# Cross-attention MLP and router stage: reordered Tensor engine schedule, activation copies moved to ScalarE, residual add split into halves, early Gelu table load

A Trainium2 kernel in raw Bass, reviewed for correctness before it was run.

## The reference

~~~python
import numpy as np
import jax
import jax.numpy as jnp
def _softmax(x, axis=-1):
    return jax.nn.softmax(x, axis=axis)
def _gelu(x):
    return jax.nn.gelu(x, approximate=True)
def _silu(x):
    return jax.nn.silu(x)
def _sigmoid(x):
    return jax.nn.sigmoid(x)
def _layernorm(x, axis=-1, eps=1e-05):
    m = jnp.mean(x, axis=axis, keepdims=True)
    v = jnp.var(x, axis=axis, keepdims=True)
    return (x - m) / jnp.sqrt(v + eps)
def _scatter_add(tgt, idx, src, axis=0):
    return tgt.at[idx].add(src)
def _segment_sum(src, seg, n):
    return jax.ops.segment_sum(src, seg, n)
kernel_name = 'mk_decoder_preln_d1_seqx_r4_97a4d4'
def setup_inputs(seed: int=0):
    np.random.seed(seed)
    _w = jnp.asarray
    def _rec_inputs():
        import jax
        import jax.numpy as jnp
        _rk = jax.random.key(seed)
        x = -0.0003929 + 0.9999 * jax.random.normal(jax.random.fold_in(_rk, 1), (1, 2048, 256), jnp.float32)
        _lenS = 2048 - jax.random.randint(jax.random.fold_in(_rk, 7), (1,), 0, max(1, 2048 // 4) + 1, jnp.int32)
        _lenS2 = 1601 - jax.random.randint(jax.random.fold_in(_rk, 8), (1,), 0, max(1, 1601 // 4) + 1, jnp.int32)
        _ctx_768P = jax.random.normal(jax.random.fold_in(_rk, 11), (1, 16, 192), jnp.float32)
        _ctx_768c = jax.random.dirichlet(jax.random.fold_in(_rk, 511), 0.3 * jnp.ones((16,), jnp.float32), (1, 1601))
        _ctx_768t = jnp.einsum('bsk,bkd->bsd', _ctx_768c, _ctx_768P)
        _ctx_768t = _ctx_768t * jax.lax.rsqrt(jnp.mean(jnp.square(_ctx_768t)) + 1e-12) * 0.953939
        ctx_768 = -0.00055796 + 0.999787 * (_ctx_768t + 0.3 * jax.random.normal(jax.random.fold_in(_rk, 611), (1, 1601, 192), jnp.float32))
        return (x, ctx_768)
    x, ctx_768 = _rec_inputs()
    def _L0_attn_setup():
        import jax, jax.numpy as jnp
        import numpy as np
        import math
        D_MODEL = 256
        HEAD_DIM = 128
        BATCH, SEQ = (4, 1024)
        key = jax.random.key(seed)
        ks = jax.random.split(key, 10)
        s_in = 1.0 / math.sqrt(D_MODEL)
        s_out = 1.0 / math.sqrt(HEAD_DIM)
        x = jax.random.normal(ks[0], (BATCH, SEQ, D_MODEL), dtype=jnp.float32)
        wavelengths = jnp.arange(1, HEAD_DIM + 1, dtype=jnp.float32) * 2.0 * math.pi / HEAD_DIM
        phase_bias = jnp.zeros((HEAD_DIM,), dtype=jnp.float32)
        Wq = jax.random.uniform(ks[1], (HEAD_DIM, D_MODEL), jnp.float32, -s_in, s_in)
        bq = jax.random.uniform(ks[2], (HEAD_DIM,), jnp.float32, -s_in, s_in)
        Wk = jax.random.uniform(ks[3], (HEAD_DIM, D_MODEL), jnp.float32, -s_in, s_in)
        bk = jax.random.uniform(ks[4], (HEAD_DIM,), jnp.float32, -s_in, s_in)
        Wv = jax.random.uniform(ks[5], (HEAD_DIM, D_MODEL), jnp.float32, -s_in, s_in)
        bv = jax.random.uniform(ks[6], (HEAD_DIM,), jnp.float32, -s_in, s_in)
        Wo = jax.random.uniform(ks[7], (D_MODEL, HEAD_DIM), jnp.float32, -s_out, s_out)
        bo = jax.random.uniform(ks[8], (D_MODEL,), jnp.float32, -s_out, s_out)
        return {'x': x, 'wavelengths': wavelengths, 'phase_bias': phase_bias, 'Wq': Wq, 'bq': bq, 'Wk': Wk, 'bk': bk, 'Wv': Wv, 'bv': bv, 'Wo': Wo, 'bo': bo}
    _L0_attn_all = _L0_attn_setup()
    _L0_attn_in = {k: v for k, v in _L0_attn_all.items() if k in ('wavelengths', 'phase_bias', 'Wq', 'bq', 'Wk', 'bk', 'Wv', 'bv', 'Wo', 'bo')}
    del _L0_attn_all
    def _L0_xattn_setup():
        import jax, jax.numpy as jnp
        import numpy as np
        IMAGE_DIM = 256
        TEXT_DIM = 192
        NUM_HEADS = 16
        HEAD_DIM = IMAGE_DIM // NUM_HEADS
        key = jax.random.key(seed)
        ks = jax.random.split(key, 14)
        B, N, M = (4, 1024, 128)
        s_img = 1.0 / np.sqrt(IMAGE_DIM)
        s_txt = 1.0 / np.sqrt(TEXT_DIM)
        s_ff = 1.0 / np.sqrt(2 * IMAGE_DIM)
        return {'x': jax.random.normal(ks[0], (B, N, IMAGE_DIM), jnp.float32), 'y': jax.random.normal(ks[1], (B, M, TEXT_DIM), jnp.float32), 'Wq': jax.random.normal(ks[2], (IMAGE_DIM, IMAGE_DIM), jnp.float32) * s_img, 'bq': jax.random.normal(ks[3], (IMAGE_DIM,), jnp.float32) * s_img, 'Wk': jax.random.normal(ks[4], (TEXT_DIM, IMAGE_DIM), jnp.float32) * s_txt, 'bk': jax.random.normal(ks[5], (IMAGE_DIM,), jnp.float32) * s_txt, 'Wv': jax.random.normal(ks[6], (TEXT_DIM, IMAGE_DIM), jnp.float32) * s_txt, 'bv': jax.random.normal(ks[7], (IMAGE_DIM,), jnp.float32) * s_txt, 'W1': jax.random.normal(ks[8], (IMAGE_DIM, 2 * IMAGE_DIM), jnp.float32) * s_img, 'b1': jax.random.normal(ks[9], (2 * IMAGE_DIM,), jnp.float32) * s_img, 'W2': jax.random.normal(ks[10], (2 * IMAGE_DIM, IMAGE_DIM), jnp.float32) * s_ff, 'b2': jax.random.normal(ks[11], (IMAGE_DIM,), jnp.float32) * s_ff}
    _L0_xattn_all = _L0_xattn_setup()
    _L0_xattn_in = {k: v for k, v in _L0_xattn_all.items() if k in ('Wq', 'bq', 'Wk', 'bk', 'Wv', 'bv', 'W1', 'b1', 'W2', 'b2')}
    del _L0_xattn_all
    def _L0_ffn_setup():
        import jax, jax.numpy as jnp
        import numpy as np
        B, S, D, F, E = (4, 512, 256, 1024, 8)
        key = jax.random.key(seed)
        ks = jax.random.split(key, 7)
        s1 = 1.0 / np.sqrt(D)
        s2 = 1.0 / np.sqrt(F)
        x = jax.random.normal(ks[0], (B, S, D), dtype=jnp.float32)
        W1 = jax.random.uniform(ks[1], (E, D, F), jnp.float32, -s1, s1)
        b1 = jax.random.uniform(ks[2], (E, F), jnp.float32, -s1, s1)
        W2 = jax.random.uniform(ks[3], (E, F, D), jnp.float32, -s2, s2)
        b2 = jax.random.uniform(ks[4], (E, D), jnp.float32, -s2, s2)
        Wr = jax.random.uniform(ks[5], (D, E), jnp.float32, -s1, s1)
        br = jax.random.uniform(ks[6], (E,), jnp.float32, -s1, s1)
        return {'x': x, 'W1': W1, 'b1': b1, 'W2': W2, 'b2': b2, 'Wr': Wr, 'br': br}
    _L0_ffn_all = _L0_ffn_setup()
    _L0_ffn_in = {k: v for k, v in _L0_ffn_all.items() if k in ('W1', 'b1', 'W2', 'b2', 'Wr', 'br')}
    del _L0_ffn_all
    return {'x': x, 'ctx_768': ctx_768, 'L0_attn_wavelengths': _L0_attn_in['wavelengths'], 'L0_attn_phase_bias': _L0_attn_in['phase_bias'], 'L0_attn_Wq': _L0_attn_in['Wq'], 'L0_attn_bq': _L0_attn_in['bq'], 'L0_attn_Wk': _L0_attn_in['Wk'], 'L0_attn_bk': _L0_attn_in['bk'], 'L0_attn_Wv': _L0_attn_in['Wv'], 'L0_attn_bv': _L0_attn_in['bv'], 'L0_attn_Wo': _L0_attn_in['Wo'], 'L0_attn_bo': _L0_attn_in['bo'], 'L0_xattn_Wq': _L0_xattn_in['Wq'], 'L0_xattn_bq': _L0_xattn_in['bq'], 'L0_xattn_Wk': _L0_xattn_in['Wk'], 'L0_xattn_bk': _L0_xattn_in['bk'], 'L0_xattn_Wv': _L0_xattn_in['Wv'], 'L0_xattn_bv': _L0_xattn_in['bv'], 'L0_xattn_W1': _L0_xattn_in['W1'], 'L0_xattn_b1': _L0_xattn_in['b1'], 'L0_xattn_W2': _L0_xattn_in['W2'], 'L0_xattn_b2': _L0_xattn_in['b2'], 'L0_ffn_W1': _L0_ffn_in['W1'], 'L0_ffn_b1': _L0_ffn_in['b1'], 'L0_ffn_W2': _L0_ffn_in['W2'], 'L0_ffn_b2': _L0_ffn_in['b2'], 'L0_ffn_Wr': _L0_ffn_in['Wr'], 'L0_ffn_br': _L0_ffn_in['br']}
def reference(x, ctx_768, L0_attn_wavelengths, L0_attn_phase_bias, L0_attn_Wq, L0_attn_bq, L0_attn_Wk, L0_attn_bk, L0_attn_Wv, L0_attn_bv, L0_attn_Wo, L0_attn_bo, L0_xattn_Wq, L0_xattn_bq, L0_xattn_Wk, L0_xattn_bk, L0_xattn_Wv, L0_xattn_bv, L0_xattn_W1, L0_xattn_b1, L0_xattn_W2, L0_xattn_b2, L0_ffn_W1, L0_ffn_b1, L0_ffn_W2, L0_ffn_b2, L0_ffn_Wr, L0_ffn_br):
    import jax
    import jax.numpy as jnp
    def _L0_attn_ref(x, wavelengths, phase_bias, Wq, bq, Wk, bk, Wv, bv, Wo, bo):
        import jax, jax.numpy as jnp
        import numpy as np
        import math
        D_MODEL = 256
        HEAD_DIM = 128
        BATCH, SEQ = (4, 1024)
        Q = jnp.einsum('bsd,hd->bsh', x, Wq) + bq
        K = jnp.einsum('bsd,hd->bsh', x, Wk) + bk
        V = jnp.einsum('bsd,hd->bsh', x, Wv) + bv
        inv_w = 1.0 / (wavelengths + 1e-08)
        theta_q = Q * inv_w + phase_bias
        theta_k = K * inv_w + phase_bias
        sim = jnp.einsum('bqh,bkh->bqk', jnp.cos(theta_q), jnp.cos(theta_k)) + jnp.einsum('bqh,bkh->bqk', jnp.sin(theta_q), jnp.sin(theta_k))
        weights = jax.nn.softmax(sim / math.sqrt(HEAD_DIM), axis=-1)
        out = jnp.einsum('bqk,bkh->bqh', weights, V)
        return jnp.einsum('bqh,dh->bqd', out, Wo) + bo
    def _L0_xattn_ref(x, y, Wq, bq, Wk, bk, Wv, bv, W1, b1, W2, b2):
        import jax, jax.numpy as jnp
        import numpy as np
        IMAGE_DIM = 256
        TEXT_DIM = 192
        NUM_HEADS = 16
        HEAD_DIM = IMAGE_DIM // NUM_HEADS
        B, N, _ = x.shape
        M = y.shape[1]
        q = (x @ Wq + bq).reshape(B, N, NUM_HEADS, HEAD_DIM)
        k = (y @ Wk + bk).reshape(B, M, NUM_HEADS, HEAD_DIM)
        v = (y @ Wv + bv).reshape(B, M, NUM_HEADS, HEAD_DIM)
        scale = 1.0 / np.sqrt(HEAD_DIM)
        scores = jnp.einsum('bnhd,bmhd->bhnm', q, k) * scale
        attn = jax.nn.softmax(scores, axis=-1)
        out = jnp.einsum('bhnm,bmhd->bnhd', attn, v).reshape(B, N, IMAGE_DIM)
        h = jax.nn.relu(out @ W1 + b1)
        return h @ W2 + b2
    def _L0_ffn_ref(x, W1, b1, W2, b2, Wr, br):
        import jax, jax.numpy as jnp
        import numpy as np
        B, S, D, F, E = (4, 512, 256, 1024, 8)
        b, s, d = x.shape
        e = Wr.shape[1]
        logits = x @ Wr + br
        idx = jnp.argmax(logits, axis=-1)
        probs = jax.nn.softmax(logits, axis=-1)
        gates = jnp.take_along_axis(probs, idx[..., None], axis=-1)[..., 0]
        xf = x.reshape(-1, d)
        idxf = idx.reshape(-1)
        gf = gates.reshape(-1)
        out = jnp.zeros_like(xf)
        for ei in range(e):
            h = jax.nn.gelu(xf @ W1[ei] + b1[ei], approximate=False)
            y = h @ W2[ei] + b2[ei]
            mask = (idxf == ei).astype(xf.dtype)
            out = out + y * (gf * mask)[:, None]
        return out.reshape(b, s, d)
    x = x + _L0_attn_ref(_layernorm(x, axis=-1), L0_attn_wavelengths, L0_attn_phase_bias, L0_attn_Wq, L0_attn_bq, L0_attn_Wk, L0_attn_bk, L0_attn_Wv, L0_attn_bv, L0_attn_Wo, L0_attn_bo)
    x = x + _L0_xattn_ref(_layernorm(x, axis=-1), ctx_768, L0_xattn_Wq, L0_xattn_bq, L0_xattn_Wk, L0_xattn_bk, L0_xattn_Wv, L0_xattn_bv, L0_xattn_W1, L0_xattn_b1, L0_xattn_W2, L0_xattn_b2)
    x = x + _L0_ffn_ref(_layernorm(x, axis=-1), L0_ffn_W1, L0_ffn_b1, L0_ffn_W2, L0_ffn_b2, L0_ffn_Wr, L0_ffn_br)
    return x
_drawn_inputs = setup_inputs
def setup_inputs(seed=0):
    import zlib
    import numpy as np
    out = dict(_drawn_inputs(seed))
    spreads = {'L0_attn_phase_bias': (0.0, 2.0)}
    factors = {'L0_attn_wavelengths': 8.0,
     'L0_attn_Wq': 8.0,
     'L0_attn_bq': 43.484,
     'L0_attn_Wk': 8.0,
     'L0_attn_bk': 64.0,
     'L0_attn_Wv': 6.613,
     'L0_attn_bv': 2.719,
     'L0_attn_Wo': 2.706,
     'L0_xattn_bq': 5.908,
     'L0_xattn_bk': 64.0,
     'L0_ffn_b1': 8.0,
     'L0_ffn_b2': 8.0,
     'L0_ffn_br': 4.907}
    for name, (base, spread) in spreads.items():
        noise = np.random.default_rng([zlib.crc32(name.encode()), seed]).standard_normal(out[name].shape)
        drawn = base * np.exp(spread * noise) if base else spread * noise
        out[name] = jnp.asarray(drawn.astype(out[name].dtype))
    for name, factor in factors.items():
        out[name] = (out[name] * factor).astype(out[name].dtype)
    return out
~~~

## The kernel before

This version passed the check below.

Parts that the change does not touch are left out, as marked.

~~~python
from contextlib import ExitStack
import math
import concourse.bass as bass
from concourse import mybir
F32 = mybir.dt.float32
BF16 = mybir.dt.bfloat16
F16 = mybir.dt.float16
I32 = mybir.dt.int32
U32 = mybir.dt.uint32
ALU = mybir.AluOpType
ACT = mybir.ActivationFunctionType
AX = mybir.AxisListType
ds = bass.ds
P = 128
T = 2048
D = 256
KD = D // P
NT = T // P
QC = 512
NQ = T // QC
TPC = QC // P
HD = 128
S_PAIRS = NT // 2
M = 1601
YD = 192
YC = YD // 2
NH = 16
DH = D // NH
G = 4
NG = NH // G
MT = -(-M // P)
MLAST = M - (MT - 1) * P
VW = DH + 1
F1 = 512
NF1 = F1 // P
E = 8
F = 1024
NF = F // P
NB = (T + E * (P - 1)) // P
NB_LOOP = 18
NB_TAIL = [[b] for b in range(NB_LOOP, NB)]
KCH = [(0, 400), (400, 400), (800, 400), (1200, 401)]
PARTS_Q = [0, 0, 0, 1, 1, 2]
PARTS_K = [0, 1, 2, 0, 1, 0]
RS = 6 * DH
EPS = 1e-5
TWO_PI = 2.0 * math.pi
C1 = 6.28125
C2 = TWO_PI - C1
MAGIC = 1.5 * 2.0 ** 23
PI_IN = 3.14159250
TAIL_LINKS = 34
LEAST_RECIPROCAL = 1e-30
class Chain:
# ... lines 55 to 64 left out
    def enter(self, i, per):
        self.saved = (self.base + self.n, per)
        self.base, self.n = i * per + (self.base + self.n), 0
    def leave(self, count):
        start, per = self.saved
        assert self.n == per, (self.n, per)
        self.base, self.n = start + count * per, 0
def layer(nc, a, out):
    ctx = ExitStack()
    with ctx:
        def sb(name, shape, dt=F32):
            return ctx.enter_context(nc.sbuf_tensor(name, shape, dt))
        def sem(name):
            return ctx.enter_context(nc.semaphore(name))
        k_parts = nc.dram_tensor("k_parts", [3, D, M], BF16, kind="Internal").ap()
        q_parts = nc.dram_tensor("q_parts", [3, D, T], BF16, kind="Internal").ap()
        b1_parts = nc.dram_tensor("b1_parts", [3, E * F], BF16, kind="Internal").ap()
        x_rows = nc.dram_tensor("x_rows", [T, 2 * D], F32, kind="Internal").ap()
# ... lines 83 to 157 left out
        xn1 = w1e[:, 5120:9216].rearrange("p (t n) -> p t n", n=D)
        xn = pbuf[:, :, :].rearrange("p a (t n) -> p (a t) n", n=D)
        hs = [pbuf[:, b, :] for b in range(2)]
        hT = [pbuf[:, 2 + b, :].rearrange("p (f n) -> p f n", f=NF) for b in range(2)]
# ... lines 162 to 170 left out
        RV = 3072
# ... lines 172 to 182 left out
        bl_f = vbuf[:, 1600:1624]
        revi = sb("revi", [P, E])
        gate = sb("gate", [P, NT])
        top = sb("top", [P, TPC])
        top_all = vbuf[:, 1624:1640]
        rank = sb("rank", [P, NT])
        full = sb("full", [P, NT])
        after = lambda i, n: duo[:, 4096 + 24 * i:4096 + 24 * i + n]
        token_in = after(0, 24).bitcast(U32)
        token_out = after(1, 24).bitcast(U32)
        slot_gate = after(2, 24)
        bl_e = after(3, 24).bitcast(I32)
        gate_b = after(4, 1)
        n_blocks = after(5, 1).bitcast(I32)[0:1, :]
        psum = ctx.enter_context(nc.psum_tensor("psum", [P, 8, 512], F32))
        ld_y = sem("ld_y"); ld_small = sem("ld_small"); ld_x = [sem(f"ld_x{q}") for q in range(NQ)]
        ld_ws = sem("ld_ws"); ld_wqkv = sem("ld_wqkv"); ld_w1e = sem("ld_w1e"); ld_w2e = sem("ld_w2e"); ld_b1e = sem("ld_b1e"); ld_b2e = sem("ld_b2e")
        consts = sem("consts"); late_consts = sem("late_consts")
        dve_own = sem("dve_own"); pool_own = sem("pool_own"); act_own = sem("act_own")
        k_proj = sem("k_proj"); k_evac = sem("k_evac"); k_split = sem("k_split"); k_stored = sem("k_stored")
        v_proj = sem("v_proj"); v_evac = sem("v_evac"); o_clear = sem("o_clear")
        col_ok = sem("col_ok"); xn_ok = sem("xn_ok"); norm_ok = sem("norm_ok"); xn_T = sem("xn_T"); xT_ok = sem("xT_ok")
        qkv_mm = sem("qkv_mm"); th_ok = sem("th_ok"); lo_ok = sem("lo_ok"); abs_ok = sem("abs_ok"); v_ok = sem("v_ok"); ones_ok = sem("ones_ok"); ang_ok = sem("ang_ok"); sc_ok = sem("sc_ok")
        bo_added = sem("bo_added")
        s_mm = sem("s_mm"); s_exp = sem("s_exp"); s_pv = sem("s_pv"); s_acc = sem("s_acc"); o_evac = sem("o_evac")
        acc_ok = sem("acc_ok"); den_mm = sem("den_mm"); aT_ok = sem("aT_ok"); wo_mm = sem("wo_mm"); res_ok = sem("res_ok")
        xn2_ok = sem("xn2_ok"); xn2_T = sem("xn2_T"); x2T_ok = sem("x2T_ok"); q_mm = sem("q_mm"); q_ok = sem("q_ok")
        q_split = sem("q_split"); q_stored = sem("q_stored")
        st_k0 = sem("st_k0"); st_q0 = sem("st_q0"); st_ld = [sem(f"st_ld{g}") for g in range(NG)]
# ... lines 212 to 215 left out
        b2_added = sem("b2_added"); b1_stored = sem("b1_stored")
        f_tr = sem("f_tr"); f_xT = sem("f_xT"); f_h = sem("f_h"); f_relu = sem("f_relu"); f_y = sem("f_y"); f_res = sem("f_res")
        xn3_ok = sem("xn3_ok"); r_tr = sem("r_tr"); r_xT = sem("r_xT"); r_lg = sem("r_lg")
        r_sub = sem("r_sub"); r_exp = sem("r_exp"); r_one = sem("r_one"); r_rank = sem("r_rank"); r_used = sem("r_used"); r_blk = sem("r_blk")
        r_to = sem("r_to"); r_table = sem("r_table"); r_slots = sem("r_slots"); row_st = [sem(f"row_st{q}") for q in range(NQ)]
# ... lines 221 to 225 left out
        BQ, PH, WL, BV = 0, 1, 2, 4
        BK = 3
# ... lines 228 to 233 left out
        def _(sp):
            xv = a["x"].rearrange("b (t p) n -> p (b t) n", p=P)
            for q in range(NQ):
                sp.dma_start(res[:, q * TPC:(q + 1) * TPC, :], xv[:, q * TPC:(q + 1) * TPC, :]).then_inc(ld_x[q], 16)
                if q == 0:
                    sp.dma_start(wqkv, a["wqkv"].rearrange("w (c p) n -> p w c n", c=KD)).then_inc(ld_wqkv, 16)
            def q_stack(g, r, c0, cn, signal):
                sp.dma_start(qst[g][r * DH:(r + 1) * DH, :, c0:c0 + cn],
                             q_parts[PARTS_Q[r], g * G * DH:(g + 1) * G * DH, c0:c0 + cn].rearrange("(h d) t -> d h t", d=DH)
                             ).then_inc(signal, 16)
            for u in range(NQ):
                sp.wait_ge(q_split, u + 1)
# ... lines 246 to 255 left out
            for g in range(1, NG):
                if g == 1:
                    sp.wait_ge(q_mm, 2 * NQ)
                    sp.wait_ge(q_split, NQ)
                if g == 3:
# ... lines 261 to 283 left out
            def tokens(q):
                rows_v = x_rows.rearrange("(t p) n -> p t n", p=P)
                tiles = slice(q * TPC, (q + 1) * TPC)
                sp.wait_ge(xn3_ok, q + 1)
                sp.dma_start(rows_v[:, tiles, 0:D], xn[:, tiles, :]).then_inc(row_st[q], 16)
                sp.dma_start(rows_v[:, tiles, D:2 * D], res[:, tiles, :]).then_inc(row_st[q], 16)
            for e in range(E - 1):
                w2(e)
            for q in range(NQ - 1):
                tokens(q)
            sp.wait_ge(f_tr, KD * NQ)
            sp.wait_ge(b1_stored, 48)
            sp.dma_start(b1p, b1_parts).then_inc(ld_b1e, 16)
            tokens(NQ - 1)
            sp.wait_ge(f_y, NQ)
            w2(E - 1)
            for q in range(NQ):
                sp.wait_ge(row_st[q], 32)
            sp.dma_start(b2e, a["b2"].partition_broadcast(P)).then_inc(ld_b2e, 16)
            sp.wait_ge(ld_b2e, 16)
        @block.gpsimd
        def _(pool):
            ch = Chain(pool, pool_own)
            pool.memset(half_pi[:, :], math.pi / 2).then_inc(consts, 1)
            pool.memset(ones[:, :], 1.0).then_inc(consts, 1)
            pool.memset(ones_b[:, :], 1.0).then_inc(consts, 1)
            ch.inc(pool.memset(ident[:, :], 0.0))
# ... lines 311 to 316 left out
            def low_parts(q):
                for w in range(2):
                    for c, src in ((1, th[q % 2]), (0, tn[q % 2])):
                        pool.wait_ge(sc_ok, 4 * q + 2 * w + 2 - c)
                        pool.tensor_tensor(sc_lo[w][:, c, q * QC:q * QC + QC], src[:, w], sc_hi[w][:, c, q * QC:q * QC + QC],
                                           ALU.subtract).then_inc(lo_ok, 1)
            def add_bo(q):
# ... lines 324 to 340 left out
            ch.link(pool.tensor_tensor(ksum[:, :, 0:1], ksum[:, :, 0:1], ksum[:, :, 1:2], ALU.add))
            ch.link(pool.tensor_scalar(kneg[:, :], ksum[:, :, 0], -1.0 / M, None, ALU.mult))
            for c in range(KD):
                ch.inc(pool.tensor_scalar(kf[:, c], kf[:, c], kneg[:, c:c + 1], None, ALU.add))
            ch.wait()
            pool.wait_ge(xn_T, 2 * NQ)
# ... lines 347 to 375 left out
            def scatter(b, j):
                pool.wait_ge(g_ys, b + 1)
                pool.indirect_dma_start(out=out_rows, out_offset=bass.IndirectOffsetOnAxis(ap=token_out[:, b:b + 1], axis=0),
                                        in_=ys[j], in_offset=None, bounds_check=T - 1, oob_is_err=False).then_inc(g_st[j], 16)
            def gather_next(b, j):
                pool.wait_ge(g_tr, b - 1)
# ... lines 382 to 407 left out
        def _(pe):
# ... lines 409 to 492 left out
            def tail_q(u):
                pe.wait_ge(x2T_ok, 2 * u + 2)
                for c in range(KD):
                    for k in range(KD):
                        mm = pe.matmul(bank(5 + c), wq_x[:, k, c * P:c * P + P], xT[0][:, k, :], start=(k == 0), stop=(k == KD - 1))
                    mm.then_inc(q_mm, 1)
            def self_unit(u):
                for i in range(S_PAIRS):
# ... lines 501 to 572 left out
            def c_turn(u):
                pe.wait_ge(c_evac, u + 1)
                if not (isinstance(u, int) and u == 0):
                    pe.wait_ge(c_xo, u)
                for t in range(TPC):
                    mm = pe.transpose(psum[:, 7, t * P:t * P + P], oT[:, t * P:t * P + P], ident[:, :])
                mm.then_inc(c_tr, 1)
            def cross_unit(u, g, qc, first):
                g_before = g if not isinstance(qc, int) else g - 1
                for t in range(MT):
                    if t == 0 and not first:
                        c_values(u - 1, g_before, MT - 2)
                    c_scores(u, g, qc, t, 0)
                    if t >= 2:
                        c_values(u, g, t - 2)
                    elif t == 1 and not first:
                        c_values(u - 1, g_before, MT - 1)
                    c_scores(u, g, qc, t, 1)
                    if t == 3 and not first:
                        c_turn(u - 1)
            pe.wait_ge(o_clear, 1)
# ... lines 594 to 626 left out
                        for k in range(MT):
                            n = P if k < MT - 1 else MLAST
                            mm = pe.matmul(psum[:, 0, 0:VW], gpT[0:n, k, :], vx[0:n, k, ds(h * VW, VW)], start=(k == 0), stop=(k == MT - 1))
                        mm.then_inc(m_pv, 1)
                pe.wait_ge(m_out, NT * NH + 1)
            def f_turn(q):
                if q == 0:
                    pe.wait_ge(c_exp, 2 * MT * NQ * NG)
                    pe.wait_ge(c_xo, NQ * NG)
                for k in range(KD):
                    if q >= 2:
                        pe.wait_ge(r_xT, 2 * (q - 2) + k + 1)
                    for t in range(TPC):
                        mm = pe.transpose(bank(k)[:, t * P:t * P + P], xo[:, q * TPC + t, k * P:k * P + P], ident[:, :])
                    mm.then_inc(f_tr, 1)
            def f_up(q):
                pe.wait_ge(f_xT, 2 * q + 2)
                for f in range(NF1):
                    i = NF1 * q + f
                    if i >= 3:
                        pe.wait_ge(f_relu, i - 2)
                    for k in range(KD):
                        mm = pe.matmul(bank(2 + i % 3), w1_x[:, k, f * P:f * P + P], xT[q % 2][:, k, :], start=(k == 0), stop=(k == KD - 1))
                    mm.then_inc(f_h, 1)
            def f_down(q):
                pe.wait_ge(f_relu, NF1 * (q + 1))
                if q:
                    pe.wait_ge(f_res, q)
                for t in range(TPC):
                    for f in range(NF1):
                        mm = pe.matmul(psum[:, 6 + t // 2, (t % 2) * D:(t % 2) * D + D], h_x[:, f, t * P:t * P + P], w2_x[:, f, :],
                                       start=(f == 0), stop=(f == NF1 - 1))
                mm.then_inc(f_y, 1)
            def f_router(q):
                pe.wait_ge(xn3_ok, q + 1)
                for k in range(KD):
                    for t in range(TPC):
                        mm = pe.transpose(bank(k)[:, t * P:t * P + P], xn[:, q * TPC + t, k * P:k * P + P], ident[:, :])
                    mm.then_inc(r_tr, 1)
                pe.wait_ge(r_xT, 2 * q + 2)
                if q:
                    pe.wait_ge(r_one, q)
                    if q > 1:
                        pe.wait_ge(r_used, q if q == NQ - 1 else q - 1)
                for t in range(TPC):
                    for k in range(KD):
                        mm = pe.matmul(psum[:, 5, (q * TPC + t) * E:(q * TPC + t + 1) * E], xn3T[:, k, t * P:t * P + P], wr[:, k, :],
                                       start=(k == 0), stop=(k == KD - 1))
                    mm.then_inc(r_lg, 1)
            def f_rank(q):
                pe.wait_ge(r_one, q + 1)
                if q:
                    pe.wait_ge(r_used, q)
                o_q = oneh[:, q * TPC:(q + 1) * TPC, :].rearrange("p t e -> p (t e)")
                pe.matmul(psum[:, 5, P:P + TPC * E], tri[:, :], o_q, start=True, stop=True)
                pe.matmul(psum[:, 5, P + TPC * E:P + 2 * TPC * E], ones[:, :], o_q, start=True, stop=True).then_inc(r_rank, 1)
            for q in range(NQ):
                f_turn(q)
                f_up(q)
                if q:
                    f_router(q - 1)
                if q >= 2:
                    f_rank(q - 2)
                f_down(q)
            f_rank(NQ - 2)
            f_router(NQ - 1)
            f_rank(NQ - 1)
            pe.wait_ge(r_to, 3)
            for t in range(NT):
                mm = pe.matmul(psum[:, 7, 0:72], in_block[:, t, :], to_block[:, t, :, :].rearrange("p w b -> p (w b)"),
                               start=(t == 0), stop=(t == NT - 1))
            mm.then_inc(r_table, 1)
            def expert(b):
                return pe.value_load(bl_e[0:1, ds(b, 1)], min_val=0, max_val=E - 1)
            def g_turn(b, j, half):
                pe.wait_ge(g_ld[j], 16 * (half + 1))
                if not (isinstance(b, int) and b == 0):
                    pe.wait_ge(g_xT, b)
                for k in range(KD):
                    mm = pe.transpose(psum[:, 6, k * P:k * P + P], xg[j][:, k * P:k * P + P], ident[:, :])
                mm.then_inc(g_tr, 1)
            def g_up(b, j):
                e = expert(b)
                pe.wait_ge(g_xT, b + 1)
                if not (isinstance(b, int) and b < 2):
                    pe.wait_ge(g_act, b - 1)
                for n in range(2):
# ... lines 714 to 717 left out
            def g_hidden(b, j):
                pe.wait_ge(g_act, b + 1)
                if not (isinstance(b, int) and b == 0):
                    pe.wait_ge(g_hTa, b)
                    pe.wait_ge(g_hTd, b)
# ... lines 723 to 725 left out
            def g_down(b, j):
                e = expert(b)
                pe.wait_ge(g_hTa, b + 1)
                pe.wait_ge(g_hTd, b + 1)
                if not (isinstance(b, int) and b == 0):
                    pe.wait_ge(g_sum, b)
                for f in range(NF):
# ... lines 733 to 759 left out
        def _(act):
# ... lines 761 to 779 left out
            def x_turned(q):
                for k in range(KD):
                    act.wait_ge(xn_T, 2 * q + k + 1)
                    if q >= 2:
                        act.wait_ge(qkv_mm, 3 * (q - 1))
                    act.copy(xT[q % 2][:, k, :], psum[:, turn_banks[q][k], :]).then_inc(xT_ok, 1)
            def angles(q):
                for w in range(2):
# ... lines 788 to 791 left out
            def sines(q):
                chunk, th_q, tn_q = ds(q * QC, QC), th[q % 2], tn[q % 2]
                for w in range(2):
# ... lines 795 to 799 left out
                    act.activation(th_q[:, w], th_q[:, w], ACT.Sin).then_inc(sc_ok, 1)
                    act.activation(sc_hi[w][:, 0, chunk], tn_q[:, w], ACT.Sin, bias=half_pi[:, 0:1], scale=-1.0).then_inc(act_own, 1)
                    act.wait_ge(act_own, 4 * q + 2 * w + 2)
                    act.activation(tn_q[:, w], tn_q[:, w], ACT.Sin, bias=half_pi[:, 0:1], scale=-1.0).then_inc(sc_ok, 1)
            act.wait_ge(consts, 5)
            def exp_self(u, i):
# ... lines 806 to 816 left out
            def tail_xT(u):
                for k in range(KD):
                    act.wait_ge(xn2_T, 2 * u + k + 1)
                    act.copy(xT[0][:, k, :], psum[:, 6 + k, :]).then_inc(x2T_ok, 1)
            def tail_q(u):
                for c in range(KD):
                    act.wait_ge(q_mm, 2 * u + c + 1)
                    if c == 0 and not (isinstance(u, int) and u == 0):
                        act.wait_ge(q_split, u)
# ... lines 826 to 858 left out
            def cross_value(t):
                n = P if t < MT - 1 else MLAST
                act.wait_ge(v_proj, t + 1)
                act.copy(vx[0:n, t, :].rearrange("p (h w) -> p h w", w=VW)[:, :, 0:DH],
                         psum[0:n, t % 4, 0:D].rearrange("p (h d) -> p h d", d=DH)).then_inc(v_evac, 1)
            for t in range(10):
# ... lines 865 to 869 left out
            def exp_cross(u):
                for i in range(2 * MT):
# ... lines 872 to 874 left out
                    if 2 <= t < MT - 1:
                        act.wait_ge(c_pv, MT * u + t - 1)
                    elif not isinstance(u, int):
                        act.wait_ge(c_pv, MT * u if t == MT - 1 else MT * u - 2 + t)
                    act.activation(p_slot(i)[0:n, :], psum[0:n, 2 * (i % 3):2 * (i % 3) + 2, :].rearrange("p b n -> p (b n)"),
# ... lines 880 to 884 left out
            with act.If(act.value_load(again[0:1, 0:1], min_val=0, max_val=P) > 0):
                with act.Fori(0, NT * NH) as i:
                    act.wait_ge(m_max, i + 1)
                    sc_m = 1.0 / math.sqrt(DH)
                    act.activation(gp[:, 0:1600].rearrange("p (c n) -> p c n", c=4), psum[:, 0:4, 0:400], ACT.Exp,
                                   bias=small[:, 1:2], scale=sc_m).then_inc(m_exp, 1)
                    act.activation(gp[:, 1600:M], psum[:, 3, 400:401], ACT.Exp, bias=small[:, 1:2], scale=sc_m).then_inc(m_exp, 1)
                    act.wait_ge(m_tr, i + 1)
                    act.copy(gpT[:, 0:MT - 1, :], psum[:, 4:7, :].rearrange("p b (k n) -> p (b k) n", n=P)).then_inc(m_pT, 1)
                    act.copy(gpT[0:MLAST, MT - 1, :], psum[0:MLAST, 7, 0:P]).then_inc(m_pT, 1)
            def xn3_turned(q):
                for k in range(KD):
                    act.wait_ge(r_tr, 2 * q + k + 1)
                    if q:
                        act.wait_ge(r_lg, NT // NQ * q)
                    act.copy(xn3T[:, k, :], psum[:, k, :]).then_inc(r_xT, 1)
            for q in range(NQ):
                for f in range(NF1):
                    i = NF1 * q + f
                    act.wait_ge(f_h, i + 1)
                    if q:
                        act.wait_ge(f_y, q)
                    act.activation(h_x[:, f, :], psum[:, 2 + i % 3, :], ACT.Relu, bias=cols[:, XB1 + f:XB1 + f + 1]).then_inc(f_relu, 1)
                if q:
                    xn3_turned(q - 1)
            xn3_turned(NQ - 1)
            act.wait_ge(r_sub, NQ)
            act.wait_ge(f_y, NQ)
            act.activation(probs, l2, ACT.Exp).then_inc(r_exp, 1)
            def rows_turned(b, j):
                act.wait_ge(g_tr, b + 1)
                if not (isinstance(b, int) and b < 2):
                    act.wait_ge(g_h, b - 1)
                act.copy(xgT[j], psum[:, 6, 0:KD * P].rearrange("p (k n) -> p k n", k=KD)).then_inc(g_xT, 1)
            def gelu(b, j):
                act.wait_ge(g_h, b + 1)
                if not (isinstance(b, int) and b < 2):
                    act.wait_ge(g_ht, b - 1)
                act.activation(hs[j], psum[:, 2 * j:2 * j + 2, :].rearrange("p b n -> p (b n)"), ACT.Gelu).then_inc(g_act, 1)
            def hidden_turned(b, j):
                act.wait_ge(g_ht, b + 1)
                if not (isinstance(b, int) and b < 2):
                    act.wait_ge(g_y, b - 1)
                act.copy(hT[j][:, 0:4, :], psum[:, 4, :].rearrange("p (f n) -> p f n", f=4)).then_inc(g_hTa, 1)
            rows_turned(0, 0)
            rows_turned(1, 1)
# ... lines 931 to 943 left out
            filled = act.value_load(n_blocks, min_val=0, max_val=NB)
            for blocks in NB_TAIL:
                with act.If(filled > blocks[0]):
                    for b in blocks:
                        hidden_turned(b, b % 2)
                        if b + 2 < NB:
                            rows_turned(b + 2, b % 2)
                        if b + 1 < NB:
                            gelu(b + 1, (b + 1) % 2)
        @block.vector
        def _(dve):
            ch = Chain(dve, dve_own)
            def norm_stats(src, stats, mv, nv, nt, rstd, count):
                ch.inc(dve.memset(nv, 0.0))
                for t in range(count):
                    ch.inc(dve.bn_stats(stats[:, t, :], src[:, t, :]))
                ch.wait()
                ch.inc(dve.memset(nt, 0.0))
                for t in range(count):
                    ch.inc(dve.bn_aggr(mv[:, t, :], stats[:, t, :]))
                ch.wait()
                ch.link(dve.tensor_scalar(nv, mv[:, :, 1], EPS, None, ALU.add))
                ch.link(dve.tensor_scalar(rstd.bitcast(I32), nv.bitcast(I32), -0.5, float(0x5F3759DF), ALU.mult, ALU.add))
                for _ in range(3):
                    ch.link(dve.tensor_tensor(nt, rstd, rstd, ALU.mult))
                    ch.link(dve.tensor_tensor(nt, nt, nv, ALU.mult))
                    ch.link(dve.tensor_scalar(nt, nt, -0.5, 1.5, ALU.mult, ALU.add))
                    ins = dve.tensor_tensor(rstd, rstd, nt, ALU.mult)
                    if _ < 2:
                        ch.link(ins)
                return ins
            def rsqrt_norm(src, dst, signal):
                ch.link(norm_stats(src, stats, mv, nv[:, :], nt1[:, :], rstd[:, :], TPC))
                for t in range(TPC):
                    ins = dve.tensor_scalar(dst[:, t, :], src[:, t, :], mv[:, t, 0:1], rstd[:, t:t + 1], ALU.subtract, ALU.mult)
                    if t < TPC - 1:
                        ch.inc(ins)
                ins.then_inc(signal, 1)
            dve.memset(vx.rearrange("p t (h w) -> p t h w", w=VW)[:, :, :, DH:VW], 1.0).then_inc(ones_ok, 1)
            dve.memset(rmin[:, :, :], 1.0).then_inc(q_stored, 48)
            def norm1(q):
                dve.wait_ge(ld_x[q], 16)
                rsqrt_norm(res[:, q * TPC:(q + 1) * TPC, :], xn1[:, q * TPC:(q + 1) * TPC, :], xn_ok)
            def angles(q):
                for w in range(2):
                    th_q = th[q % 2][:, w]
                    dve.wait_ge(th_ok, 2 * q + w + 1)
                    ch.link(dve.tensor_scalar(turns, th_q, 1.0 / TWO_PI, MAGIC, ALU.mult, ALU.add))
                    ch.link(dve.tensor_scalar(turns, turns, MAGIC, None, ALU.subtract))
                    ch.link(dve.scalar_tensor_tensor(out=th_q, in0=turns, scalar=-C1, in1=th_q, op0=ALU.mult, op1=ALU.add))
                    ch.link(dve.scalar_tensor_tensor(out=th_q, in0=turns, scalar=-C2, in1=th_q, op0=ALU.mult, op1=ALU.add))
# ... lines 995 to 1000 left out
            dve.wait_ge(ld_small, 64)
            ch.link(dve.tensor_scalar(inv_w[:, 1:2], cols[:, WL:WL + 1], 1e-8, None, ALU.add))
            ch.link(dve.reciprocal(inv_w[:, 0:1], inv_w[:, 1:2]))
            dve.tensor_scalar(bqk[:, 0:1], cols[:, BQ:BQ + 1], inv_w[:, 0:1], cols[:, PH:PH + 1], ALU.mult, ALU.add).then_inc(col_ok, 1)
# ... lines 1005 to 1008 left out
            for q in (2, 3):
                dve.wait_ge(ld_x[q], 16)
            norm_stats(res[:, 2 * TPC:NT, :], stats_late, mv_late, nv_late, nt_late, rstd_late, 2 * TPC).then_inc(norm_ok, 1)
            for q in (1, 2):
                angles(q)
# ... lines 1014 to 1030 left out
            def tail_norm(u):
# ... lines 1032 to 1035 left out
                ch.link(dve.tensor_tensor(aT, o_raw, rden, ALU.mult))
                dve.tensor_scalar(aT, aT, cols[:, BV:BV + 1], None, ALU.add).then_inc(aT_ok, 1)
            def tail_res(u):
                dve.wait_ge(wo_mm, u + 1)
                r = res[:, ds(u * TPC, TPC), :]
                ch.link(dve.tensor_tensor(r.rearrange("p t n -> p (t n)"), r.rearrange("p t n -> p (t n)"),
                                          psum[:, 6:8, :].rearrange("p b n -> p (b n)"), ALU.add))
                rsqrt_norm(r, xn2, xn2_ok)
            def split_q(u):
                dve.wait_ge(q_ok, 2 * u + 2)
# ... lines 1046 to 1095 left out
            ch.link(dve.tensor_reduce(small[:, 1:2], rmin[:, :, :], AX.XY, ALU.min))
            dve.tensor_scalar(small[:, 0:1], small[:, 1:2], LEAST_RECIPROCAL, None, ALU.is_lt).then_inc(bad_ok, 1)
            dve.wait_ge(bad_mm, 1)
            dve.tensor_copy(again[:, :], psum[:, 7, 0:1]).then_inc(flag_ok, 1)
            dve.wait_ge(flag_ok, 1)
            with dve.If(dve.value_load(again[0:1, 0:1], min_val=0, max_val=P) > 0):
                dve.memset(small[:, 0:1], 0.0).then_inc(m_out, 1)
                with dve.Fori(0, NH) as h:
                    with dve.Fori(0, NT) as t:
                        i = h * NT + t
                        dve.wait_ge(m_out, i + 1)
                        dve.wait_ge(m_mm, i + 1)
                        dve.tensor_reduce(small[:, 0:1], psum[:, 0:4, 0:401], AX.XY, ALU.max).then_inc(m_red, 1)
                        dve.wait_ge(m_red, 2 * i + 1)
                        dve.tensor_scalar(small[:, 1:2], small[:, 0:1], -1.0 / math.sqrt(DH), None, ALU.mult).then_inc(m_max, 1)
                        dve.wait_ge(m_pv, i + 1)
                        dve.reciprocal(rden_x[:, 0, 0:1], psum[:, 0, DH:VW]).then_inc(m_red, 1)
                        dve.wait_ge(m_red, 2 * i + 2)
                        dve.scalar_tensor_tensor(out=duo[:, ds(t * D + h * DH, DH)], in0=psum[:, 0, 0:DH], scalar=rden_x[:, 0, 0:1],
                                                 in1=rows[:, ds(D + h * DH, DH)], op0=ALU.mult, op1=ALU.add).then_inc(m_out, 1)
            dve.wait_ge(b2_added, 1)
            def turned(q):
                for k in range(KD):
                    dve.wait_ge(f_tr, 2 * q + k + 1)
                    if q == 0:
                        dve.wait_ge(q_mm, 2 * NQ)
                    dve.tensor_copy(xT[q % 2][:, k, :], psum[:, k, :]).then_inc(f_xT, 1)
            def choose(q):
                tiles = slice(q * TPC, (q + 1) * TPC)
                dve.wait_ge(r_lg, TPC * (q + 1))
                if q:
                    dve.wait_ge(r_rank, q)
                else:
                    dve.wait_ge(late_consts, 5)
                ch.link(dve.tensor_tensor(lg, psum[:, 5, TPC * E * q:TPC * E * (q + 1)].rearrange("p (t e) -> p t e", e=E),
                                          br_b.unsqueeze(1).to_broadcast([P, TPC, E]), ALU.add))
                ch.link(dve.tensor_reduce(lmax, lg, AX.X, ALU.max))
                lmax_b = lmax.unsqueeze(2).to_broadcast([P, TPC, E])
                revi_b = revi[:, :].unsqueeze(1).to_broadcast([P, TPC, E])
# ... lines 1135 to 1139 left out
                dve.wait_ge(r_one, q + 1)
            def place(q):
                tiles = slice(q * TPC, (q + 1) * TPC)
                dve.wait_ge(r_rank, q + 1)
                in_bank = lambda i: psum[:, 5, P + TPC * E * i:P + TPC * E * (i + 1)].rearrange("p (t e) -> p t e", e=E)
                for t in range(TPC):
                    ch.link(dve.tensor_tensor(base[:, q * TPC + t + 1, :], base[:, q * TPC + t, :], in_bank(1)[:, t, :], ALU.add))
# ... lines 1147 to 1150 left out
                ch.link(dve.tensor_scalar(full[:, tiles], rank[:, tiles], 1.0 / P, -0.5 + 0.5 / P, ALU.mult, ALU.add))
                ch.link(dve.tensor_scalar(full[:, tiles], full[:, tiles], MAGIC, None, ALU.add))
                ch.link(dve.tensor_scalar(full[:, tiles], full[:, tiles], MAGIC, None, ALU.subtract))
                ch.link(dve.scalar_tensor_tensor(out=rank[:, tiles], in0=full[:, tiles], scalar=-float(P), in1=rank[:, tiles],
                                                 op0=ALU.mult, op1=ALU.add))
                dve.wait_ge(row_st[q // 2], 32)
                dve.wait_ge(r_tr, 2 * (q // 2) + 2)
                ch.inc(dve.tensor_tensor(in_block[:, tiles, :], lane.unsqueeze(1).to_broadcast([P, TPC, P]),
                                         rank[:, tiles].unsqueeze(2).to_broadcast([P, TPC, P]), ALU.is_equal))
            ch.inc(dve.memset(base[:, 0, :], 0.0))
            for i in range(2):
                ch.inc(dve.memset(cum[i], 0.0))
            turned(0)
            for q in range(NQ):
                dve.wait_ge(f_y, q + 1)
                r = res[:, q * TPC:(q + 1) * TPC, :]
                dve.tensor_tensor(r.rearrange("p t n -> p (t n)"), r.rearrange("p t n -> p (t n)"),
                                  psum[:, 6:8, :].rearrange("p b n -> p (b n)"), ALU.add).then_inc(f_res, 1)
                if q + 1 < NQ:
                    turned(q + 1)
                dve.wait_ge(f_res, q + 1)
                rsqrt_norm(r, xn[:, q * TPC:(q + 1) * TPC, :], xn3_ok)
                if q:
                    choose(q - 1)
                if q >= 2:
                    place(q - 2)
            place(NQ - 2)
            choose(NQ - 1)
            place(NQ - 1)
            e_cols = slice(4, 4 + E)
            ch.link(dve.tensor_scalar(nb, base[:, NT, :], 1.0 / P, 0.5 - 0.5 / P, ALU.mult, ALU.add))
            ch.link(dve.tensor_scalar(nb, nb, MAGIC, None, ALU.add))
            ch.link(dve.tensor_scalar(cum[0][:, e_cols], nb, MAGIC, None, ALU.subtract))
            cc = 0
            for s_ in (1, 2, 4):
                ch.link(dve.tensor_tensor(cum[1 - cc][:, e_cols], cum[cc][:, e_cols], cum[cc][:, 4 - s_:4 - s_ + E], ALU.add))
                cc = 1 - cc
            first_block = cum[cc][:, 3:3 + E].unsqueeze(1).to_broadcast([P, NT, E])
            ch.link(dve.tensor_tensor(prod, oneh, first_block, ALU.mult))
            ch.link(dve.tensor_reduce(top_all, prod, AX.X, ALU.add))
            ch.link(dve.tensor_tensor(full[:, :], full[:, :], top_all, ALU.add))
            per_block = lambda x: x.unsqueeze(2).to_broadcast([P, NT, 24])
            dve.tensor_tensor(to_block[:, :, 2, :], bl_i.unsqueeze(1).to_broadcast([P, NT, 24]), per_block(full[:, :]), ALU.is_equal).then_inc(r_to, 1)
            dve.wait_ge(r_to, 1)
# ... lines 1195 to 1208 left out
            ch.link(dve.tensor_scalar(bl_f, psum[:, 7, 48:72], -1.0, 1.0, ALU.mult, ALU.add))
            ch.link(dve.tensor_scalar(bl_f, bl_f, pad_row, None, ALU.mult))
            ch.link(dve.tensor_tensor(bl_f, bl_f, psum[:, 7, 0:24], ALU.add))
            dve.tensor_copy(token_out, bl_f).then_inc(r_slots, 2)
            def expert(b):
                return dve.value_load(bl_e[0:1, ds(b, 1)], min_val=0, max_val=E - 1)
            def hidden_turned(b, j):
                dve.wait_ge(g_ht, b + 1)
                dve.tensor_copy(hT[j][:, 4:8, :], psum[:, 5, :].rearrange("p (f n) -> p f n", f=4)).then_inc(g_hTd, 1)
            def residuals(b, j, half):
                dve.wait_ge(g_ld[j], 16 * (half + 1))
                dve.tensor_copy(rs[j], xg[j][:, D:2 * D]).then_inc(g_rs, 1)
            def result(b, j, half):
                e = expert(b)
                dve.wait_ge(g_y, b + 1)
                if not (isinstance(b, int) and b < 2):
                    dve.wait_ge(g_st[j], 16 * half)
                dve.tensor_tensor(ys[j], psum[:, 7, 0:D], b2e[:, ds(e * D, D)], ALU.add).then_inc(g_sum, 1)
                dve.tensor_copy(gate_b, slot_gate[:, ds(b, 1)]).then_inc(g_gate, 1)
                dve.wait_ge(g_sum, b + 1)
                dve.wait_ge(g_gate, b + 1)
                dve.wait_ge(g_rs, b + 1)
                dve.scalar_tensor_tensor(out=ys[j], in0=ys[j], scalar=gate_b, in1=rs[j], op0=ALU.mult, op1=ALU.add).then_inc(g_ys, 1)
                dve.wait_ge(g_ys, b + 1)
            residuals(0, 0, 0)
# ... lines 1234 to 1253 left out
def kernel(**inputs):
# ... lines 1255 to 1273 left out
    for name, x in arrays.items():
        x = np.ascontiguousarray(x)
        feeds[f"in_{name}"] = x
        args[name] = nc.dram_tensor(f"in_{name}", x.shape, mybir.dt.from_np(x.dtype), kind="ExternalInput").ap()
    out = nc.dram_tensor("out_0", (1, T, D), F32, kind="ExternalOutput").ap()
# ... lines 1279 to 1282 left out
~~~

## The change

The change shortens the stage between cross attention and the experts. ScalarE now evacuates the `xo` transposes, which frees VectorE, and the next quarter's transposes are issued right after `f_down`. The residual add goes bank by bank, so the norm's first statistics overlap the second half of the down projection. Router logits and ranks are moved to where their inputs are ready, and a one-column Gelu loads its activation table before the experts need it.

~~~diff
--- before.py
+++ after.py
@@ -191,9 +191,9 @@
         token_in = after(0, 24).bitcast(U32)
         token_out = after(1, 24).bitcast(U32)
         slot_gate = after(2, 24)
         bl_e = after(3, 24).bitcast(I32)
-        gate_b = after(4, 1)
+        gate_b, spare = after(4, 1), after(6, 1)
         n_blocks = after(5, 1).bitcast(I32)[0:1, :]
         psum = ctx.enter_context(nc.psum_tensor("psum", [P, 8, 512], F32))
         ld_y = sem("ld_y"); ld_small = sem("ld_small"); ld_x = [sem(f"ld_x{q}") for q in range(NQ)]
         ld_ws = sem("ld_ws"); ld_wqkv = sem("ld_wqkv"); ld_w1e = sem("ld_w1e"); ld_w2e = sem("ld_w2e"); ld_b1e = sem("ld_b1e"); ld_b2e = sem("ld_b2e")
@@ -294,9 +294,9 @@
             sp.wait_ge(f_tr, KD * NQ)
             sp.wait_ge(b1_stored, 48)
             sp.dma_start(b1p, b1_parts).then_inc(ld_b1e, 16)
             tokens(NQ - 1)
-            sp.wait_ge(f_y, NQ)
+            sp.wait_ge(f_y, 2 * NQ)
             w2(E - 1)
             for q in range(NQ):
                 sp.wait_ge(row_st[q], 32)
             sp.dma_start(b2e, a["b2"].partition_broadcast(P)).then_inc(ld_b2e, 16)
@@ -635,8 +635,10 @@
                     pe.wait_ge(c_xo, NQ * NG)
                 for k in range(KD):
                     if q >= 2:
                         pe.wait_ge(r_xT, 2 * (q - 2) + k + 1)
+                    elif q:
+                        pe.wait_ge(f_xT, k + 1)
                     for t in range(TPC):
                         mm = pe.transpose(bank(k)[:, t * P:t * P + P], xo[:, q * TPC + t, k * P:k * P + P], ident[:, :])
                     mm.then_inc(f_tr, 1)
             def f_up(q):
@@ -649,21 +651,25 @@
                         mm = pe.matmul(bank(2 + i % 3), w1_x[:, k, f * P:f * P + P], xT[q % 2][:, k, :], start=(k == 0), stop=(k == KD - 1))
                     mm.then_inc(f_h, 1)
             def f_down(q):
                 pe.wait_ge(f_relu, NF1 * (q + 1))
-                if q:
-                    pe.wait_ge(f_res, q)
                 for t in range(TPC):
+                    if q and t % 2 == 0:
+                        pe.wait_ge(f_res, 2 * (q - 1) + t // 2 + 1)
                     for f in range(NF1):
                         mm = pe.matmul(psum[:, 6 + t // 2, (t % 2) * D:(t % 2) * D + D], h_x[:, f, t * P:t * P + P], w2_x[:, f, :],
                                        start=(f == 0), stop=(f == NF1 - 1))
-                mm.then_inc(f_y, 1)
-            def f_router(q):
+                    if t % 2:
+                        mm.then_inc(f_y, 1)
+                    if q == NQ - 1 and t == 2:
+                        f_rank(NQ - 2)
+            def f_turn3(q):
                 pe.wait_ge(xn3_ok, q + 1)
                 for k in range(KD):
                     for t in range(TPC):
                         mm = pe.transpose(bank(k)[:, t * P:t * P + P], xn[:, q * TPC + t, k * P:k * P + P], ident[:, :])
                     mm.then_inc(r_tr, 1)
+            def f_logits(q):
                 pe.wait_ge(r_xT, 2 * q + 2)
                 if q:
                     pe.wait_ge(r_one, q)
                     if q > 1:
@@ -679,18 +685,25 @@
                     pe.wait_ge(r_used, q)
                 o_q = oneh[:, q * TPC:(q + 1) * TPC, :].rearrange("p t e -> p (t e)")
                 pe.matmul(psum[:, 5, P:P + TPC * E], tri[:, :], o_q, start=True, stop=True)
                 pe.matmul(psum[:, 5, P + TPC * E:P + 2 * TPC * E], ones[:, :], o_q, start=True, stop=True).then_inc(r_rank, 1)
+            f_turn(0)
             for q in range(NQ):
-                f_turn(q)
                 f_up(q)
                 if q:
-                    f_router(q - 1)
-                if q >= 2:
+                    f_turn3(q - 1)
+                if q == NQ - 1:
+                    f_logits(q - 1)
                     f_rank(q - 2)
                 f_down(q)
-            f_rank(NQ - 2)
-            f_router(NQ - 1)
+                if q + 1 < NQ:
+                    f_turn(q + 1)
+                    if q:
+                        f_logits(q - 1)
+                    if q >= 2:
+                        f_rank(q - 2)
+            f_turn3(NQ - 1)
+            f_logits(NQ - 1)
             f_rank(NQ - 1)
             pe.wait_ge(r_to, 3)
             for t in range(NT):
                 mm = pe.matmul(psum[:, 7, 0:72], in_block[:, t, :], to_block[:, t, :, :].rearrange("p w b -> p (w b)"),
@@ -897,21 +910,29 @@
                     act.wait_ge(r_tr, 2 * q + k + 1)
                     if q:
                         act.wait_ge(r_lg, NT // NQ * q)
                     act.copy(xn3T[:, k, :], psum[:, k, :]).then_inc(r_xT, 1)
+            def turned(q):
+                for k in range(KD):
+                    act.wait_ge(f_tr, 2 * q + k + 1)
+                    act.copy(xT[q % 2][:, k, :], psum[:, k, :]).then_inc(f_xT, 1)
+            turned(0)
             for q in range(NQ):
                 for f in range(NF1):
                     i = NF1 * q + f
                     act.wait_ge(f_h, i + 1)
                     if q:
-                        act.wait_ge(f_y, q)
+                        act.wait_ge(f_y, 2 * q)
                     act.activation(h_x[:, f, :], psum[:, 2 + i % 3, :], ACT.Relu, bias=cols[:, XB1 + f:XB1 + f + 1]).then_inc(f_relu, 1)
                 if q:
                     xn3_turned(q - 1)
+                if q + 1 < NQ:
+                    turned(q + 1)
             xn3_turned(NQ - 1)
             act.wait_ge(r_sub, NQ)
-            act.wait_ge(f_y, NQ)
+            act.wait_ge(f_y, 2 * NQ)
             act.activation(probs, l2, ACT.Exp).then_inc(r_exp, 1)
+            act.activation(spare, half_pi[:, :], ACT.Gelu)
             def rows_turned(b, j):
                 act.wait_ge(g_tr, b + 1)
                 if not (isinstance(b, int) and b < 2):
                     act.wait_ge(g_h, b - 1)
@@ -952,11 +973,13 @@
                             gelu(b + 1, (b + 1) % 2)
         @block.vector
         def _(dve):
             ch = Chain(dve, dve_own)
-            def norm_stats(src, stats, mv, nv, nt, rstd, count):
+            def norm_stats(src, stats, mv, nv, nt, rstd, count, before_third=None):
                 ch.inc(dve.memset(nv, 0.0))
                 for t in range(count):
+                    if t == 2 and before_third:
+                        before_third()
                     ch.inc(dve.bn_stats(stats[:, t, :], src[:, t, :]))
                 ch.wait()
                 ch.inc(dve.memset(nt, 0.0))
                 for t in range(count):
@@ -971,10 +994,10 @@
                     ins = dve.tensor_tensor(rstd, rstd, nt, ALU.mult)
                     if _ < 2:
                         ch.link(ins)
                 return ins
-            def rsqrt_norm(src, dst, signal):
-                ch.link(norm_stats(src, stats, mv, nv[:, :], nt1[:, :], rstd[:, :], TPC))
+            def rsqrt_norm(src, dst, signal, before_third=None):
+                ch.link(norm_stats(src, stats, mv, nv[:, :], nt1[:, :], rstd[:, :], TPC, before_third))
                 for t in range(TPC):
                     ins = dve.tensor_scalar(dst[:, t, :], src[:, t, :], mv[:, t, 0:1], rstd[:, t:t + 1], ALU.subtract, ALU.mult)
                     if t < TPC - 1:
                         ch.inc(ins)
@@ -1113,14 +1136,8 @@
                         dve.wait_ge(m_red, 2 * i + 2)
                         dve.scalar_tensor_tensor(out=duo[:, ds(t * D + h * DH, DH)], in0=psum[:, 0, 0:DH], scalar=rden_x[:, 0, 0:1],
                                                  in1=rows[:, ds(D + h * DH, DH)], op0=ALU.mult, op1=ALU.add).then_inc(m_out, 1)
             dve.wait_ge(b2_added, 1)
-            def turned(q):
-                for k in range(KD):
-                    dve.wait_ge(f_tr, 2 * q + k + 1)
-                    if q == 0:
-                        dve.wait_ge(q_mm, 2 * NQ)
-                    dve.tensor_copy(xT[q % 2][:, k, :], psum[:, k, :]).then_inc(f_xT, 1)
             def choose(q):
                 tiles = slice(q * TPC, (q + 1) * TPC)
                 dve.wait_ge(r_lg, TPC * (q + 1))
                 if q:
@@ -1159,23 +1176,25 @@
                                          rank[:, tiles].unsqueeze(2).to_broadcast([P, TPC, P]), ALU.is_equal))
             ch.inc(dve.memset(base[:, 0, :], 0.0))
             for i in range(2):
                 ch.inc(dve.memset(cum[i], 0.0))
-            turned(0)
             for q in range(NQ):
-                dve.wait_ge(f_y, q + 1)
+                if q == NQ - 1:
+                    choose(q - 1)
+                    place(q - 2)
+                    place(q - 1)
                 r = res[:, q * TPC:(q + 1) * TPC, :]
-                dve.tensor_tensor(r.rearrange("p t n -> p (t n)"), r.rearrange("p t n -> p (t n)"),
-                                  psum[:, 6:8, :].rearrange("p b n -> p (b n)"), ALU.add).then_inc(f_res, 1)
-                if q + 1 < NQ:
-                    turned(q + 1)
-                dve.wait_ge(f_res, q + 1)
-                rsqrt_norm(r, xn[:, q * TPC:(q + 1) * TPC, :], xn3_ok)
-                if q:
+                def add(h):
+                    dve.wait_ge(f_y, 2 * q + h + 1)
+                    half = r[:, 2 * h:2 * h + 2, :].rearrange("p t n -> p (t n)")
+                    dve.tensor_tensor(half, half, psum[:, 6 + h, :], ALU.add).then_inc(f_res, 1)
+                    dve.wait_ge(f_res, 2 * q + h + 1)
+                add(0)
+                rsqrt_norm(r, xn[:, q * TPC:(q + 1) * TPC, :], xn3_ok, lambda: add(1))
+                if 0 < q < NQ - 1:
                     choose(q - 1)
-                if q >= 2:
-                    place(q - 2)
-            place(NQ - 2)
+                    if q >= 2:
+                        place(q - 2)
             choose(NQ - 1)
             place(NQ - 1)
             e_cols = slice(4, 4 + E)
             ch.link(dve.tensor_scalar(nb, base[:, NT, :], 1.0 / P, 0.5 - 0.5 / P, ALU.mult, ALU.add))
~~~

## The check

The check is the build for the chip, then a run in the instruction-level simulator with its race detector on. The run must end, and the outputs must be finite and agree with the reference within bounds. The ways it can end:

A. it passes
B. a data race: two accesses to the same memory (SBUF, PSUM or DRAM) that nothing orders, a PSUM bank conflict among them
C. a semaphore race: a wait that different increments can meet, or an increment or clear that is not ordered with a wait and can change what the wait sees
D. deadlock or hang: instructions wait on each other for ever, whether the build finds the cycle, the simulator stops, or the run times out
E. NaN or inf turns up in an output or on the way
F. wrong values: finite, but they differ from the reference by more than the check allows
G. a read of memory that was never written or still holds another tile's data, or an access out of bounds
H. the build refuses the kernel: no space, an operand or instruction that the hardware rules do not allow, or a check of the builder such as low-precision accumulation
I. the chip stops the program with an error

## The review, before the run

**Counts of `f_y` and `f_res`.** `f_down` now gives two `f_y` increments per quarter (t = 1 and t = 3), 8 in all.
- The visible waiters were all rescaled: SP and the final ScalarE wait use `2 * NQ`, the relu uses `2 * q`, and VectorE uses `2 * q + h + 1`.
- `f_res` also doubles. At q = 1 the PE waits for 1 before bank 6 and 2 before bank 7; at q = 3 it waits for 5 and 6. Each value is the add that read that bank one quarter earlier.
- While VectorE reads bank 6, the PE writes bank 7 or waits.

**Banks 0 and 1.** The PE writes them in the order turn0, turn1, turn3(0), turn2, turn3(1), turn3, turn3(2), turn3(3). ScalarE reads in that same order.
- turn1 waits for `f_xT` k+1.
- turn3(0), turn3(1) and turn3(2) follow `f_up`, which waits for `f_xT` 4, 6 and 8.
- turn2 and turn3 wait for `r_xT` 1, 2 and 3, 4.
- turn3(3) follows `f_logits(2)`, which waits for `r_xT` 6.

All are ordered.

**`xT`.** The dropped `q_mm` wait is covered, because ScalarE's own `tail_q` waits for `q_mm` up to 8. Writing `xT[0]` for q = 2 comes after ScalarE saw `f_h` 4, so `f_up(0)` has finished reading.

**Bank 5.** PE order is logits0, logits1, rank0, logits2, rank1, rank2, logits3, rank3. VectorE order is choose0, choose1, place0, choose2, place1, place2, choose3, place3.
- logits1 waits for `r_one` 1, and choose1 waits for `r_rank` 1.
- logits2 waits for `r_one` 2 and `r_used` 1.
- rank2 waits for `r_one` 3 and `r_used` 2.
- logits3 waits for `r_used` 3, and rank3 waits for `r_one` 4.

No read overlaps a write. The accumulation groups are closed before another `start` in the bank, so clearing written-bits costs no data (the Trainium skill, PSUM page).

**Deadlock at q = 3.** VectorE runs choose2, place1 and place2 before its add. place2 needs `r_rank` 3, which comes from `f_rank(NQ - 2)` inside `f_down` after t = 2.
- That point needs `f_res` 5 and 6 (both from q = 2), `r_one` 3 (choose2) and `r_used` 2 (place1).
- choose2 needs `r_lg` 12 and `r_rank` 2, which the PE issues before `f_down(3)`.
- place2 also needs `row_st[1]` and `r_tr` 4, long since reachable.
- On ScalarE, `turned(3)` follows `xn3_turned(1)`, which needs `r_lg` 4 from logits0 one quarter earlier.

There is no cycle.

**`in_block` over `xn`.** The waits on `row_st[q // 2]` and `r_tr` still protect it. place2 running earlier touches only quarter 1 of `xn`, while the norm writes quarter 3.

**Callback in the norm.** `add(1)` runs before `bn_stats` of t = 2 and waits on `f_res` itself. It does not use `ch`, so the chain counts hold. The halves match the layout: `r[:, 2h:2h+2]` is 512 columns, the same as `psum[:, 6 + h, :]`. `f_rank` has no effect on the local `mm`.

**`h_x`.** The relu of quarter q waits for `f_y` 2q, so both halves of the previous down projection have read it.

**Lost ordering.** VectorE used to wait for `b2_added` before `turned(0)`, and ScalarE no longer inherits that. The add to `res`, which needs it, is still on VectorE behind the wait. No visible use of `xT` relies on `b2_added`.

**Numerics.** The copies stay copies and the sums keep their order.

**Least trusted place:** `act.activation(spare, half_pi[:, :], ACT.Gelu)`. `spare` is `duo[:, 4240:4241]`, written right after the Exp. It raises no semaphore. If `to_block` or a gather buffer lay there, this would be a race. What the code does show argues against that. `in_block` sits in the `xn` space, `b1p` reuses the `xo` columns, and slot 6 has no other visible name. The wait for `f_y` 8 and `r_sub` 4 puts the write after the MLP and logits reads. The width of `duo` is in omitted lines.

Chances: A 81%, B 8%, C 1%, D 3%, E 1%, F 2%, G 2%, H 2%, I 0%.

Forecast: A

## The result

The version passed the check.

## Which parts matter

Each of these was run through the same check:

- the change without its part at lines 639 to 656 (from `for t in range(TPC):`) of the kernel before: passed the check
- the change without its part at lines 975 to 1177 (from `def rsqrt_norm(src, dst, signal):`) of the kernel before: failed with a data race ("PsumBankConflict: PSUM bank conflict (core 0): DVE READ(psum) and the earlier Activation READ(psum) both use PSUM bank 0, partitions 0-31, and nothing orders them: the earlier instruction is Activation instruction #554 and engine DVE is only synchronized with Activation instructions through #553. Two engines may not access one 2048-byte PSUM bank within the same 32-partition quadrant at the same time, reads included and whether or not their bytes overlap (here partitions 0-127 on Activation and 0-127 on DVE): the bank is one single-ported RAM per partiti")

## Why

**Who empties banks 0 and 1.** This is the one place where a run with a part left out failed.
- The new ScalarE `turned(q)` copies with `act.copy(xT[q % 2][:, k, :], psum[:, k, :]).then_inc(f_xT, 1)`. The VectorE function of that name is gone, so in this stage ScalarE alone reads these banks, in its own program order.
- The run without the VectorE part put back the old `turned` and its calls, while ScalarE kept the new ones. Both engines wait for `f_tr` before copying the same bank (VectorE at q = 0 also for `q_mm`), and neither waits for the other's copy.
- That run failed with a read against a read: "DVE READ(psum) and the earlier Activation READ(psum) both use PSUM bank 0". The doubled copies explain it. The message gives no loop trip.
- The Trainium skill, "PSUM — Partial Sum Buffer", counts reads against reads as collisions too.

**Writing banks 0 and 1 again.** The run without the part at lines 639 to 656 loses `elif q: pe.wait_ge(f_xT, k + 1)`, and it passed.
- The wait is covered. `f_up(0)` already does `pe.wait_ge(f_xT, 2 * q + 2)`, which is 2, and it precedes `f_turn(1)`.
- Later writes are held by `r_xT` in `f_turn`, and by the `f_xT` wait of `f_up` or the `r_xT` wait of `f_logits` ahead of `f_turn3`.

**Banks 6 and 7.** The same run puts back `pe.wait_ge(f_res, q)`. With `f_res` now counted twice per quarter, that value alone is too low: 1 at q = 1, 2 at q = 2, 3 at q = 3, where both adds being done means 2, 4 and 6. It passed all the same.
- `f_turn3(q - 1)` comes before `f_down(q)` and does `pe.wait_ge(xn3_ok, q + 1)` with its own argument, so the value is q.
- VectorE gives that increment at the end of the norm, after both `add(0)` and `add(1)`.
- The new half-by-half waits are therefore correct and redundant in this schedule. They would matter if `f_turn3` moved behind `f_down`; this was not run.

**Doubled `f_y`.** Every visible wait was rescaled. VectorE's wait needs it: left at `f_y >= q + 1`, `add(1)` of quarter 0 could read bank 7 while PE still writes it. The relu's wait is covered: each relu also waits for `f_h` i + 1, which PE raises in `f_up(q)`, behind `f_down(q - 1)` in a queue whose matmuls complete in order. Neither was run alone.

**Bank 5 and the last quarter.**
- `f_logits` waits for `r_one` and `r_used`; `choose` waits for `r_lg` and the previous `r_rank`; `f_rank` waits for `r_one` and `r_used`; `place` waits for `r_rank`. PE and VectorE therefore take turns.
- At q = 3, VectorE runs `choose(2)`, `place(1)` and `place(2)` before the norm that gives `xn3_ok` 4. `place(2)` waits for `r_rank` 3.
- PE gives that third increment inside `f_down(3)`, before `f_turn3(3)` waits for `xn3_ok` 4. The `f_res` waits of `f_down(3)` go up to 6, from quarter 2. It also waits for `f_relu` 16, and the rank inside it for `r_one` 3 and `r_used` 2, none of which needs the last norm.
- With `f_rank(2)` placed after `f_turn3(3)`, PE would wait for the norm and VectorE for the rank, a deadlock. This was not run.

**`xT` reuse.** VectorE's old wait for `q_mm` is covered on ScalarE by `act.wait_ge(q_mm, 2 * u + c + 1)` in its own earlier `tail_q`.

**Not settled.** No run isolates the Gelu into `spare`, the rescaled `f_y` waits, or the move of `f_rank(NQ - 2)`. The pass shows that the checker found nothing wrong with the write to `spare`. The layout of `duo` stands in lines left out.

## On a chip

The pass shows that the simulator accepts the PSUM order, but no run on a chip is shown. The Trainium skill, "PSUM — Partial Sum Buffer", says that a real collision raises an error (status 1004) and that colliding reads mostly get wrong data. Whether the early Gelu hides a table load is a timing question, and nothing shown answers it.

## The review in hindsight

The forecast was right. The deciding step was to write out the order in which PE fills banks 0, 1 and 5 and match each reuse with a wait, together with the q = 3 walk, which placed `f_rank(NQ - 2)` inside `f_down` ahead of anything that needs the last norm.

The waits it named are right, but they are not alone. The review says "turn1 waits for `f_xT` k+1", and for the add banks it rests on the `f_res` values. Those waits do order the accesses, but the run without those lines passed, so something else orders them too: `f_up(0)` waiting for `f_xT` 2, and `f_turn3` waiting for `xn3_ok` before `f_down`. Both could be read in the PE loop. The review did use the `f_up` waits for the later turns.

The place it trusted least, the unsignalled write to `spare`, gave no trouble.

## What to carry to other kernels

When a PSUM evacuation moves from one engine to another, check that the old engine's copy is gone. Two reads of one bank and partition quadrant by different engines count as a conflict when nothing orders them, as the run with the VectorE part left out showed. When a semaphore's count per trip changes, rescale every wait, and look for the wait that really holds the buffer: a wait with too low a value can still pass because an earlier wait in the same queue covers it.
